# A change to a kernel

A Trainium2 kernel in raw Bass. Each change is traced through the code before it is run; then its result is given, and at the end why.

## The inputs

From the reference program:

~~~python
kernel_name = 'mk_perceiver_d2_seqx_r2_5acb4f'
~~~

The reference program's inputs, by name, type and shape:

~~~text
x: float32 [32, 32, 512]
ctx_1024: float32 [32, 257, 512]
L0_xattn_Wq: float32 [512, 512]
L0_xattn_bq: float32 [512]
L0_xattn_Wk: float32 [512, 512]
L0_xattn_bk: float32 [512]
L0_xattn_Wv: float32 [512, 512]
L0_xattn_bv: float32 [512]
L0_xattn_Wo: float32 [512, 512]
L0_xattn_bo: float32 [512]
L0_attn_Wq: float32 [512, 512]
L0_attn_Wk: float32 [512, 512]
L0_attn_Wv: float32 [512, 512]
L0_attn_gate_w: float32 [512, 512]
L0_attn_gate_b: float32 [512]
L0_attn_p_w: float32 [512, 512]
L0_attn_p_b: float32 [512]
L0_attn_out_w: float32 [512, 512]
L0_attn_out_b: float32 [512]
L0_attn_clock_w: float32 [512, 16]
L0_attn_clock_b: float32 [16]
L0_attn_ln1_g: float32 [512]
L0_attn_ln1_b: float32 [512]
L0_attn_ln2_g: float32 [512]
L0_attn_ln2_b: float32 [512]
L0_attn_mlp_w1: float32 [512, 2048]
L0_attn_mlp_b1: float32 [2048]
L0_attn_mlp_w2: float32 [2048, 512]
L0_attn_mlp_b2: float32 [512]
L0_ffn_Wg: float32 [512, 2048]
L0_ffn_bg: float32 [2048]
L0_ffn_Wu: float32 [512, 2048]
L0_ffn_bu: float32 [2048]
L0_ffn_Wd: float32 [2048, 512]
L0_ffn_bd: float32 [512]
L0_ffn_Wq: float32 [512, 512]
L0_ffn_keys: float32 [4, 64, 2, 64]
L0_ffn_down_embed: float32 [2048, 512]
L0_ffn_up_embed: float32 [2048, 512]
L1_xattn_ln_g: float32 [512]
L1_xattn_ln_b: float32 [512]
L1_xattn_Wq: float32 [512, 1024]
L1_xattn_Wkv: float32 [512, 2048]
L1_xattn_Wm: float32 [512, 1024]
L1_xattn_Wo: float32 [1024, 512]
L1_xattn_bo: float32 [512]
L1_attn_A: float32 [128]
L1_attn_Wb: float32 [512, 128]
L1_attn_bb: float32 [128]
L1_attn_Wc: float32 [128, 512]
L1_attn_bc: float32 [512]
L1_attn_Wd: float32 [512, 512]
L1_attn_bd: float32 [512]
L1_attn_Wdelta: float32 [512, 128]
L1_attn_bdelta: float32 [128]
L1_ffn_fast_b: float32 [16, 16]
L1_ffn_w_fc: float32 [2048, 512]
L1_ffn_w_proj: float32 [512, 2048]
L1_ffn_u: float32 [2048, 16]
L1_ffn_v: float32 [16, 512]
L1_ffn_gate: float32 []
~~~

## The kernel

This version passes the check below. Parts that the changes do not touch are left out, as marked.

~~~python
import numpy as np
import concourse.bass as bass
from concourse import mybir
from contextlib import ExitStack
B, L, D = 32, 32, 512
N = B * L
M = 257
KT_ = D // 128
TT = N // 128
C2 = N // 512
F = 2048
NQ = F // 512
# ... lines 13 to 17 left out
NCH, CB = N // CT, CT // L
# ... lines 19 to 23 left out
def constant_tables():
    p = np.arange(128)
    tabs = {}
    tabs["ident"] = np.eye(128)
    l = np.arange(32)
    f = np.concatenate([np.arange(17), np.arange(1, 16)])
    ang = 2 * np.pi * np.outer(l, f) / 32
    base = np.where(np.arange(32)[None, :] < 17, np.cos(ang), np.sin(ang))
    tabs["dft"] = np.kron(np.eye(4), base)
# ... lines 33 to 40 stand in the diff
        rot[i + 1, i] = 1.0
    tabs["rot"] = rot.T
    fr = np.exp(-np.arange(16, dtype=np.float32) * np.float32(np.log(10000.0) / 16))
    th = (np.arange(32, dtype=np.float32)[None, :] * fr[:, None]).astype(np.float32)
    tabs["cos"] = np.cos(th)[(p % 32) // 2]
    tabs["sin"] = np.sin(th)[(p % 32) // 2]
    tabs["causal"] = np.where(p[:, None] % 32 <= np.arange(32)[None, :], 0.0, -2.0 ** 99)
    tabs["iota"] = np.tile(np.arange(64.0), (128, 1))
    tabs["rank"] = np.tile(np.arange(8.0) - 8.0, (128, 1))
    dc = np.zeros((128, 128))
    dc[0, ::32] = 32.0
    dc[32, ::32] = 32.0
    tabs["dc"] = dc
    ex = np.zeros((128, 512))
    for c in range(512):
        ex[c // 32, c] = 1.0
    tabs["expand"] = ex
    tabs["eps"] = np.full((128, 1), EPS)
    tabs["eps2"] = np.full((128, 1), EPS * EPS)
    tabs["one"] = np.full((128, 1), 1.0)
    return {k: v.astype(np.float32) for k, v in tabs.items()}
TABLES = constant_tables()
TABLE_AT, at = {}, 0
for _k, _v in TABLES.items():
# ... lines 65 to 77 left out
def perceiver(nc, dram, out):
# ... lines 79 to 84 left out
    with ctx:
# ... lines 86 to 91 left out
        def tab(name, rows=128):
            a, n = TABLE_AT[name]
            return consts[0:rows, a:a + n]
# ... lines 95 to 97 left out
        XT = sb("XT", [128, 4, N])
# ... lines 99 to 103 left out
        last_raw = tab("rot").rearrange("p (k b) -> p k b", k=4)
        PIECES = 8
        with ExitStack() as until_last:
            def shared(name, shape):
                return until_last.enter_context(nc.sbuf_tensor(name, shape, f32))
            Y = shared("Y", [128, 4, N])
            XN = shared("XN", [128, 4, N])
            H = shared("H", [128, 2, 4, N])
# ... lines 112 to 118 left out
        with ExitStack() as until_last:
            def part(name, shape):
                return until_last.enter_context(nc.sbuf_tensor(name, shape, f32r))
            y_low = part("y_low", [128, 4, N])
            y_high = part("y_high", [128, 4, N])
            hid_high, hid_low = part("hid_high", [128, 4, N]), part("hid_low", [128, 4, N])
# ... lines 125 to 127 left out
            xn_high, xn_low = part("xn_high", [128, 4, N]), part("xn_low", [128, 4, N])
        with ExitStack() as until_last:
# ... lines 130 to 139 left out
            dx_high = shared_r("dx_high", [128, 4, N])
            over(1192)
            cth = shared_r("cth", [128, 4, 2, 256])
        with ExitStack() as until_last:
            over(28672 + N)
            z2_parts = until_last.enter_context(nc.sbuf_tensor("z2_parts", [128, N], f32r))
            over(9280 - 2 * N)
# ... lines 147 to 189 left out
        act_bank_full, act_bank_free = sem("act_bank_full"), sem("act_bank_free")
        dve_bank_full, dve_bank_free = sem("dve_bank_full"), sem("dve_bank_free")
# ... lines 192 to 207 left out
        S = {n: sem(n) for n in (
            "b_ckln", "b_clock", "b_gsp", "b_gcs", "b_gcp", "b_pdif", "b_pexp", "b_sq", "b_rn", "b_cos",
# ... lines 210 to 269 left out
        D_FIRST = len(loads)
# ... lines 271 to 287 left out
            Y[:, :, :].rearrange("p a b -> p (a b)").rearrange("p (t d) -> p t d", t=8)
        ctxT32 = Y
        VA = H[:, 0].rearrange("p a b -> p (a b)").rearrange("p (t d) -> p t d", t=8)
        bias_raw = RA["bias"][0:33]
        def first_high_of(i):
            return first_high[:, i] if i < 2 else late_high[:, i - 2]
# ... lines 294 to 300 stand in the diff
                     ("t8", (PH, 8)), ("na", (PH, 8)), ("z", (1, 4)), ("rz", (1, 4)), ("ge", (PH, 8)), ("rs", (PH, 8)),
                     ("sd", (8, 64)), ("sel", (PH, 64))])
        RT = RC
        CWQ = XN[:, 2:4].rearrange("p a b -> p (a b)").rearrange("p (k n) -> p k n", k=4)
        hid_raw = R[:, 16384:16384 + 1024].rearrange("p (i n) -> p i n", i=2)
        SJ = [H[:, 0], H[:, 1], XN]
# ... lines 307 to 310 left out
        last_rows = R[:, 9248:10272]
        RDm = region([("m256", (8, 32))], base=R[:, 14400:15592], limit=1192)
        RDa = region([("p", (4, 612)), ("kv", (2, 8, 64))], base=arena[:, 2:4, :, :].rearrange("p s a b -> p (s a b)"), limit=4096)
        XNf = XN[:, :, :].rearrange("p a b -> p (a b)")
        RDx = region([("o", (8, CT)), ("q", (2, 8, 64)), ("ptail", (1, 512)), ("aot", (2, 256))], base=XNf, limit=4096)
# ... lines 316 to 322 stand in the diff
        ct = H[:, 0, 0:2, :].rearrange("p k (b m) -> p (k b m)", b=2).rearrange("p (k b m) -> p k b m", k=4, b=2)
        ct_first = arena[:, 3, :, :].rearrange("p k (b m) -> p k b m", b=2)
        def batch_keys(bb):
            keys = kts[bb // 2 % 2].rearrange("p o i m -> p o (i m)")
            return keys[:, :, 289 * (bb % 2):289 * (bb % 2) + 289]
        def probs(bb, g, a, n):
            at_ = 320 * (bb % 2) + (a + 33 if bb % 2 else a)
            return RDa["p"][:, g, at_:at_ + n]
        tail = RD["tail"].rearrange("p o (i m) -> p o i m", i=2)
        RE = region([("dl", (1, N)), ("bb", (1, N)), ("z", (2, N)), ("t", (2, N)), ("reset", (1, N)), ("hh", (1, N)),
                     ("wc", (1, 512))])
        RE["sh"] = R[:, 13544:13544 + N].rearrange("p (b l) -> p b l", l=L)
        RF = region([("z", (1, N)), ("z2", (1, N)), ("r", (4, 512))])
# ... lines 336 to 339 left out
        e_delta_b = H[:, 0, 2, :].rearrange("p (k n) -> p k n", k=4)
        e_d = H[:, 0, 0:2, :].rearrange("p a b -> p (a b)").rearrange("p (k n) -> p k n", k=4)
        up_raw = [H[:, 1, 0:2, :].rearrange("p a b -> p (a b)").rearrange("p (k n) -> p k n", k=4),
                  H[:, 1, 2:4, :].rearrange("p a b -> p (a b)").rearrange("p (k n) -> p k n", k=4),
# ... lines 344 to 358 left out
        LNS = [dict(src=XT, dst=XN, z=rows(RB["ot"]), double=True, plain=True, g="L0_attn_ln1_g", b="L0_attn_ln1_b"),
               dict(src=Y, dst=XN, z=R[:, 8192:12288].rearrange("p (t d) -> p t d", t=TT), double=False, plain=False,
                    g="L0_attn_ln2_g", b="L0_attn_ln2_b"),
               dict(src=XT, dst=Y, z=rows(H[:, 1]), double=False, plain=False, g=None, b=None),
# ... lines 363 to 365 left out
               dict(src=XT, dst=None, z=rows(H[:, 0]), double=False, plain=False, g=None, b=None)]
        def normed(eng, l, c):
            eng.wait_ge(act_bank_free, UA.at[("feat", l, c, 3)] + 1)
        def b1_order(j):
            return [(o, c) for c in range(C2) for o in range(4)] if j == 0 else [(o, c) for o in range(4) for c in range(C2)]
        def ch(c):
            return slice(512 * c, 512 * c + 512)
        def cs(cc):
            return slice(CT * cc, CT * cc + CT)
        def tl(t):
            return slice(128 * t, 128 * t + 128)
        block = ctx.enter_context(nc.Block())
        @block.tensor
        def _(pe):
            stage = [0]
            mm = nc.tensor.matmul
# ... lines 382 to 385 left out
            def open_act(key):
                u = UA.new(key)
                if u >= 4:
                    pe.wait_ge(act_bank_free, u - 3)
                return UA.banks[u % 4]
            def open_dve(key):
                u = UV.new(key)
                if u >= 4:
                    pe.wait_ge(dve_bank_free, u - 3)
                return UV.banks[u % 4]
            def on_act(key):
                pe.wait_ge(act_bank_free, UA.at[key] + 1)
# ... lines 398 to 405 left out
            def linear(bank, w, cols_, x, xc, more=False):
                for k in range(4):
                    last = mm(bank, w[:, k, cols_], x[:, k, xc], start=(k == 0), stop=(k == 3 and not more))
                return last
            def token_rows(l, c):
                for t in range(4 * c, 4 * c + 4):
                    b = open_dve(("lt", l, t))
# ... lines 413 to 429 left out
            for t in range(TT):
                b = open_act(("ldk", t))
                for k in range(4):
                    last = mm(b[:, tl(k)], ctm[:, t, tl(k)], tab("dft"), start=True, stop=True)
                last.then_inc(act_bank_full, 1)
            for t in range(TT):
                pe.wait_ge(xn_tile, t + 1)
                b = open_dve(("ldq", t))
                for k in range(4):
                    last = mm(b[:, tl(k)], xtm[:, t, tl(k)], tab("dft"), start=True, stop=True)
# ... lines 440 to 442 left out
            for t in range(TT):
                on_dve(("ldq", t))
                for i, (name, high, low) in enumerate((("qf", lq_high, lq_low), ("kf", lk_high, lk_low))):
                    pe.wait_ge(S["a_wlo"], i + 1)
                    b = open_dve((name, t)) if i else open_act((name, t))
                    mm(b[:, :], dc_r[:, :], bias_parts[:, i, :], start=True, stop=False)
# ... lines 449 to 461 left out
            b = open_dve("corr")
            mm(b[0:32, 0:32], RA["cx"].rearrange("p a b -> p (a b)"), tab("corr"), start=True, stop=True
# ... lines 464 to 469 left out
            for c in range(C2):
                for k in range(4):
                    b = open_act(("agg", c, k))
                    for t in range(4 * c, 4 * c + 4):
                        last = mm(b[:, tl(t % 4)], VA[:, t, tl(k)], RA["mt"][:, t, :], start=True, stop=True)
                    last.then_inc(act_bank_full, 1)
            pe.wait_ge(S["a_wlo"], 4)
            for c in range(C2):
                on_act(("agg", c, 3))
                for o in range(4):
                    b = open_dve(("ao", o, c))
# ... lines 481 to 494 left out
            for c in range(C2):
# ... lines 496 to 498 left out
                for k in range(4):
                    last = mm(b[0:16, :], RB["cw"][:, k, :], XN[:, k, ch(c)], start=(k == 0), stop=(k == 3))
# ... lines 501 to 505 left out
            def clocks(o):
                pe.wait_ge(S["b_clock"], C2)
                for c in range(C2):
                    b = open_dve(("ck", o, c))
                    mm(b[:, :], tab("expand", 16)[:, tl(o)], RB["ck"][0:16, 0, ch(c)], start=True, stop=True
                       ).then_inc(dve_bank_full, 1)
            def rotations(o):
                for i, w in enumerate(("bq", "bk")):
                    for c in range(C2):
                        on_act((w, o, c))
                        b = open_dve(("r" + w, o, c))
                        mm(b[:, :], tab("rot"), H[:, 0, i, ch(c)], start=True, stop=True).then_inc(dve_bank_full, 1)
# ... lines 518 to 537 stand in the diff
                    for h in range(4):
                        hp = slice(32 * h, 32 * h + 32)
                        mm(heads[h][32 * i:32 * i + 32, 0:256].rearrange("p (x n) -> p x n", x=TT), tab("ident")[hp, hp],
                           tab("causal")[hp, :].unsqueeze(1).to_broadcast([32, TT, 32]), start=True, stop=False,
                           tile_position=(32 * h, 32 * i), skip_group_check=True)
                for tt in range(TT):
                    if tt % 4 == 0:
                        on_dve(("n", o, 1, tt // 4))
                    for i in range(4):
                        tok = slice(128 * tt + 32 * i, 128 * tt + 32 * i + 32)
                        for h in range(4):
                            hp = slice(32 * h, 32 * h + 32)
                            last = mm(heads[h][32 * i:32 * i + 32, 32 * tt:32 * tt + 32], H[hp, 0, 1, tok], H[hp, 0, 0, tok],
                                      start=False, stop=(tt == TT - 1), tile_position=(32 * h, 32 * i), skip_group_check=True)
                            if tt == TT - 1 and i == 3:
                                last.then_inc(act_bank_full, 1)
            def values(o):
                for u in range(4):
                    on_act(("s", o, 3))
                    b = open_dve(("pv", o, u))
                    for t in range(2):
                        tt = 2 * u + t
                        for h in range(4):
                            for i in range(4):
                                r = slice(32 * i, 32 * i + 32)
                                last = mm(b[r, 33 * (4 * t + h):33 * (4 * t + h) + 33], RB["p"][r, h, 32 * tt:32 * tt + 32],
                                          RB["v"][r, tt, 4 * o + h, :], start=True, stop=True, tile_position=(32 * i, 32 * i))
                    last.then_inc(dve_bank_full, 1)
            def turn(o):
                on_dve(("pv", o, 3))
                for hf in range(2):
                    b = open_act(("turn", o, hf))
                    for t in range(4):
                        last = nc.tensor.transpose(b[:, tl(t)], RB["out"][:, 4 * hf + t, :], tab("ident"))
# ... lines 572 to 578 left out
            for t in range(TT):
                b = open_act(("v", t))
                for k in range(4):
                    last = mm(b[:, :], XN[:, k, tl(t)], W("bv")[:, k, :], start=(k == 0), stop=(k == 3))
# ... lines 583 to 589 left out
            for o in range(4):
                if o < 3:
                    project(o + 1, ("bp",))
                    clocks(o + 1)
                scores(o)
                if o:
                    turn(o - 1)
                if o < 3:
# ... lines 598 to 606 stand in the diff
                free_after_act(w)
            turn(3)
            weight("bo")
            on_act(("turn", 3, 1))
            for o in range(4):
                for c in range(C2):
                    b = open_dve(("bo", o, c))
                    linear(b[:, :], W("bo"), tl(o), RB["ot"], ch(c)).then_inc(dve_bank_full, 1)
# ... lines 615 to 619 left out
            def split_linear(b, name, o, high, low, c):
                n = piece_no[(name, o)]
                pe.wait_ge(S["w_low"], n + 1)
                for k in range(4):
                    wh, wl = piece_high[:, n % PIECES, k, :], piece_low[:, n % PIECES, k, :]
                    for i, (w_, x_) in enumerate(((wh, high), (wh, low), (wl, high))):
                        last = mm(b[:, :], w_, x_[:, k, ch(c)], start=(k == 0 and i == 0), stop=(k == 3 and i == 2))
                return last
            def down(name, j, ready, first):
                for c in range(C2):
                    pe.wait_ge(ready, first + 8 * j + (4 * c + 4 if (name, j) == ("b2", 0) else 7 + c))
                    for o in range(4):
                        b = open_dve((name, j, c, o))
# ... lines 633 to 658 left out
            for t in range(TT):
                b = open_act(("sim", t))
                for j in range(4):
                    last = mm(b[:, tl(j)], H[:, 0, j, tl(t)], RC["kb"][:, j, :], start=True, stop=True)
                last.then_inc(act_bank_full, 1)
            pe.wait_ge(S["x_low"], 2 * C2)
            for j in range(NQ):
                for o in range(4):
                    for c in range(C2):
                        b = open_act(("cg", j, o, c))
                        split_linear(b, ("cg", j), o, y_high, y_low, c).then_inc(act_bank_full, 1)
                        b = open_dve(("cu", j, o, c))
# ... lines 671 to 685 left out
            def factor_rows(n):
                j, t = n // TT, n % TT
                pe.wait_ge(S["c_p"], n + 1)
                b = open_dve(("pt", j, t))
                for e in range(4):
                    last = nc.tensor.transpose(b[:, tl(e)], RC["pj"][:, t % 2, tl(e)], tab("ident"))
# ... lines 692 to 738 left out
                    last = nc.tensor.transpose(b[:, 32 * o:32 * o + 32], last_rows[0:32, tl(o)], tab("ident", 32)[:, 0:32])
# ... lines 740 to 766 left out
            def attention_scores(bb):
                tk = slice(32 * (bb % 2), 32 * (bb % 2) + 32)
                for half in range(2):
                    two = [open_act(("sc", bb, 2 * half + par)) for par in range(2)]
# ... lines 771 to 789 left out
                        last = nc.tensor.transpose(b[:, tl(g)], probs(bb, g, 128 * blk, 128), tab("ident"))
# ... lines 791 to 796 left out
            def weighted(bb):
# ... lines 798 to 800 left out
                def part(lhs, rhs, first, row, stop):
                    for g in range(4):
                        for c in range(4):
                            a = 128 * (4 * (g // 2) + c) + 64 * (g % 2)
                            last = mm(b[32 * c:32 * c + 32, 64 * g:64 * g + 64], lhs[:, 128 * g + 32 * c:128 * g + 32 * c + 32],
                                      rhs[:, a:a + 64], start=(first and g == 0), stop=stop, tile_position=(row, 32 * c),
                                      skip_group_check=True)
# ... lines 808 to 927 left out
            def low_rank_mix(c):
                on_act(("z", c))
                b = open_act(("z2", c))
                mm(b[0:LR, :], FB, RF["z"][0:16, 0, ch(c)], start=True, stop=True).then_inc(act_bank_full, 1)
# ... lines 932 to 972 left out
            def step(ins):
                ins.then_inc(step_sem, 1)
                steps[0] += 1
                eng.wait_ge(step_sem, steps[0])
# ... lines 977 to 980 left out
        def _(act):
            end_stage, step = common(act, act_step)
            fn = nc.scalar.activation
            def unit(key):
                u = UA.at[key]
                act.wait_ge(act_bank_full, u + 1)
                return UA.banks[u % 4]
            def copy_out(dst, src):
                fn(dst, src, ACT.Copy).then_inc(act_bank_free, 1)
            def vrow(key):
                act.wait_ge(dve_bank_free, UV.at[key] + 1)
            def warm():
                fn(NS["warm"][:, 0, :], tab("eps"), ACT.Sqrt)
            def deviations(l, c):
# ... lines 995 to 997 left out
                if LNS[l]["plain"]:
                    fn(NS["std1"][:, 0, tiles], var, ACT.Sqrt, bias=tab("eps"))
                if LNS[l]["double"]:
                    last = fn(NS["std"][:, 0, tiles], var, ACT.Sqrt, bias=tab("eps2"), scale=1.0 + EPS)
                else:
                    last = fn(NS["std"][:, 0, tiles], var, ACT.Sqrt, bias=tab("eps"))
                last.then_inc(n_std, 1)
            def features(l, c, dst=None, key="feat"):
                spec = LNS[l]
                for k in range(4):
                    b = unit((key, l, c, k))
                    x = (spec["dst"] if dst is None else dst)[:, k, ch(c)]
                    if spec["g"] and dst is None:
                        fn(x, b[:, :], ACT.Identity, scale=col(spec["g"], k), bias=col(spec["b"], k)).then_inc(act_bank_free, 1)
# ... lines 1012 to 1025 left out
            fn(dc_r[:, :], tab("dc", 33), ACT.Copy)
# ... lines 1027 to 1030 left out
            fn(small[:, 0:8], RA["mv"][:, :, 1], ACT.Sqrt, bias=tab("eps")).then_inc(a_std, 1)
# ... lines 1032 to 1061 left out
            def gate_half(o, c):
                fn(gate_buf[o % 2][:, ch(c)], unit(("bg", o, c))[:, :], ACT.Identity, bias=col("L0_attn_gate_b", o)
                   ).then_inc(act_bank_free, 1)
            warm()
            deviations(0, 0)
            for c in range(C2):
# ... lines 1068 to 1071 left out
                fn(RB["ck"][0:16, 0, ch(c)], b[0:16, :], ACT.Identity, bias=col("clock_b", 0, 16)).then_inc(act_bank_free, 1)
                gate_half(0, c)
            act.wait_ge(act_bank_free, UA.at[("clock", C2 - 1)] + 1)
            def log1pexp(z, t, done):
                step(fn(t, z, ACT.Abs))
                step(fn(t, t, ACT.Exp, scale=-1.0))
                fn(t, t, ACT.Ln, bias=tab("one")[0:z.shape[0], :]).then_inc(done, 1)
            log1pexp(RB["ck"][0:16, 0, :], RB["t"][0:16, 0, :], S["b_ckln"])
            def gates_in(o):
                if o:
# ... lines 1082 to 1092 stand in the diff
                    fn(p_buf[o % 2][:, ch(c)], b[:, :], ACT.Identity, bias=col("L0_attn_p_b", o)).then_inc(act_bank_free, 1)
            def gates_exp(o):
                act.wait_ge(S["b_gcs"], o + 1)
                fn(gate_buf[o % 2], RB["t"][:, 1, :], ACT.Exp).then_inc(S["b_gcp"], 1)
                act.wait_ge(S["b_pdif"], o + 1)
                fn(p_buf[o % 2], p_buf[o % 2], ACT.Exp).then_inc(S["b_pexp"], 1)
            def queries_keys(o):
                for i, w in enumerate(("bq", "bk")):
                    for c in range(C2):
# ... lines 1102 to 1108 stand in the diff
            gates_in(0)
            powers_in(0)
            gates_exp(0)
            queries_keys(0)
            for t in range(TT):
                b = unit(("v", t))
                copy_out(RB["v"][:, t, :, 0:32], b[:, :].rearrange("p (h n) -> p h n", n=32))
            gates_in(1)
            for c in range(C2):
                features(0, c, Y, "plain")
# ... lines 1119 to 1129 stand in the diff
                    queries_keys(o + 1)
                if o < 2:
                    gates_in(o + 2)
            turned(3)
            end_stage()
# ... lines 1135 to 1147 left out
            for j in range(NQ):
                for i, (o, c) in enumerate(b1_order(j)):
# ... lines 1150 to 1153 left out
                    fn(hid_raw[:, n % 2], b[:, :], ACT.Gelu, bias=col("L0_attn_mlp_b1", 4 * j + o)).then_inc(act_bank_free, 1)
                    act.wait_ge(act_bank_free, UA.at[("b1", j, o, c)] + 1)
# ... lines 1156 to 1167 left out
            for c in range(C2):
# ... lines 1169 to 1171 left out
                for o in range(4):
                    copy_out(H[:, 0, o, ch(c)], unit(("cq", o, c))[:, :])
# ... lines 1174 to 1197 left out
            for j in range(NQ):
                for o in range(4):
                    for c in range(C2):
# ... lines 1201 to 1204 left out
                        fn(RC["s"][:, u % 4, :], b[:, :], ACT.Silu, bias=col("L0_ffn_bg", 4 * j + o)
                           ).then_inc(act_bank_free, 1)
# ... lines 1207 to 1221 left out
            def hidden(j, t):
                b = unit(("ce", j, t))
                fn(SJ[j % 3][:, t % 4, ch(t // 4)], b[:, :], ACT.Silu).then_inc(act_bank_free, 1)
# ... lines 1225 to 1264 left out
            def exponentials(bb):
                for g in range(4):
# ... lines 1267 to 1273 left out
                    fn(RDa["p"][:, g, 320 * (bb % 2):320 * (bb % 2) + 289], b[:, 0:289], ACT.Exp, bias=small[:, 16 + x:17 + x], scale=HD1 ** -0.5,
                       accum_out=small[:, 24 + x:25 + x]).then_inc(act_bank_free, 1)
            def out_rows(pr):
                b = unit(("ot", pr))
                at_ = 64 * (pr % (CB // 2))
# ... lines 1279 to 1331 left out
            fn(small[:, 34:35], small[:, 33:34], ACT.Ln, bias=tab("one")).then_inc(S["e_a"], 1)
            warm()
            deviations(4, 0)
            for c in range(C2):
# ... lines 1336 to 1339 left out
                fn(RE["z"][:, 0, ch(c)], b[:, :], ACT.Identity, bias=col("L1_attn_bdelta")).then_inc(act_bank_free, 1)
            act.wait_ge(act_bank_free, UA.at[("dl", C2 - 1)] + 1)
# ... lines 1342 to 1367 left out
            act.wait_ge(act_bank_free, UA.at[("z2", 0)] + 1)
            copy_out(RF["z"][0:16, 0, ch(1)], unit(("z", 1))[0:16, :])
            low_rank_mix(1)
            act.wait_ge(act_bank_free, UA.at[("z2", 1)] + 1)
            def f_up(j, c):
                if j:
                    act.wait_ge(dve_bank_full, UV.at[("fp", j - 1, c, 3)] + 1)
                for o in range(4):
# ... lines 1376 to 1379 left out
                    fn(RF["r"][:, n % 4, :], b[:, :], ACT.Relu, scale=SCALE["s"][:, 0, 4 * j + o:4 * j + o + 1]
                       ).then_inc(act_bank_free, 1)
                    act.wait_ge(act_bank_free, UA.at[("ff", j, c, o)] + 1)
# ... lines 1383 to 1396 left out
        def _(dve):
            end_stage, step = common(dve, dve_step)
            v = nc.vector
            def unit(key):
                u = UV.at[key]
                dve.wait_ge(dve_bank_full, u + 1)
                return UV.banks[u % 4]
            def on_act(key):
                dve.wait_ge(act_bank_free, UA.at[key] + 1)
# ... lines 1406 to 1431 left out
            def add_to_stream(key, o, c, bias=None):
                b = unit(key)
                x = XT[:, o, ch(c)]
                if bias is None:
                    v.tensor_tensor(x, b[:, :], x, ALU.add).then_inc(dve_bank_free, 1)
                else:
                    v.scalar_tensor_tensor(x, b[:, :], bias, x, ALU.add, ALU.add).then_inc(dve_bank_free, 1)
# ... lines 1439 to 1454 left out
            for t in range(TT):
                dve.wait_ge(S["a_khi"], t + 1)
                b = UA.banks[UA.at[("ldk", t)] % 4]
                v.tensor_tensor(lk_low[:, :, tl(t)], b[:, :].rearrange("p (k n) -> p k n", k=4), lk_high[:, :, tl(t)].bitcast(f32),
                                ALU.subtract).then_inc(act_bank_free, 1)
# ... lines 1460 to 1467 left out
            step(v.reciprocal(small[:, 0:8], small[:, 0:8]))
# ... lines 1469 to 1481 left out
            for t in range(TT):
                on_act(("qf", t))
                b = unit(("kf", t))
                v.tensor_tensor_reduce(out=RA["qs"][:, t % 2, :], in0=RA["qs"][:, t % 2, :], in1=b[:, :], scale=1.0, scalar=0.0,
                                       op0=ALU.mult, op1=ALU.add, accum_out=RA["C"][:, 0, t:t + 1]).then_inc(dve_bank_free, 1)
# ... lines 1487 to 1494 left out
            v.tensor_tensor(RA["cx"], RA["C"][:, 0, :].unsqueeze(2).to_broadcast([128, 8, 4]),
                            tab("own_batch").unsqueeze(1).to_broadcast([128, 8, 4]), ALU.mult).then_inc(cx_ready, 1)
# ... lines 1497 to 1505 left out
            step(v.reciprocal(small[0:32, 9:10], small[0:32, 9:10]))
            step(v.tensor_scalar(e8[:, 0:TOPK], e8[:, 0:TOPK], small[0:32, 9:10], None, ALU.mult))
            eq = RA["eq"][0:32, :, :]
            step(v.tensor_tensor(eq, tab("iota", 32)[:, 0:32].unsqueeze(1).to_broadcast([32, TOPK, 32]),
                                 fi8[:, 0:TOPK].unsqueeze(2).to_broadcast([32, TOPK, 32]), ALU.is_equal))
            step(v.tensor_tensor(eq, eq, e8[:, 0:TOPK].unsqueeze(2).to_broadcast([32, TOPK, 32]), ALU.mult))
            step(v.tensor_reduce(RA["w2"][0:32, 0, :], eq.rearrange("p k t -> p t k"), AX.X, ALU.add))
# ... lines 1513 to 1515 left out
            for c in range(C2):
                for k in range(4):
                    dve.wait_ge(S["a_ahi"], 4 * c + k + 1)
                    b = UA.banks[UA.at[("agg", c, k)] % 4]
                    v.scalar_tensor_tensor(lk_low[:, k, ch(c)], b[:, :], col("L0_xattn_bv", k), lk_high[:, k, ch(c)].bitcast(f32),
                                           ALU.add, ALU.subtract).then_inc(act_bank_free, 1)
# ... lines 1522 to 1527 left out
            reset = RB["reset"]
            v.memset(RB["v"][:, :, :, 32:33], 1.0)
# ... lines 1530 to 1536 left out
            for c in range(C2):
                v.scalar_tensor_tensor(RB["ck"][0:16, 0, ch(c)], RB["ck"][0:16, 0, ch(c)], 0.0, RB["t"][0:16, 0, ch(c)],
                                       ALU.max, ALU.add).then_inc(S["b_clock"], 1)
            pcs, q, k = H[:, 1, 2, :], H[:, 0, 0, :], H[:, 0, 1, :]
            t0, t1 = RB["t"][:, 0, :], RB["t"][:, 1, :]
            byb = dict(l=L)
            rg = RB["rg"][:, 0, :]
# ... lines 1544 to 1550 stand in the diff
                pv3 = p.rearrange("p (b l) -> p b l", **byb)
# ... lines 1552 to 1560 stand in the diff
                    v.tensor_tensor(p[:, ch(c)], b[:, :], p[:, ch(c)], ALU.mult).then_inc(dve_bank_free, 1)
# ... lines 1562 to 1570 stand in the diff
                        b = unit(("r" + w, o, c))
                        v.tensor_tensor(t_[:, ch(c)].rearrange("p (b l) -> p b l", **byb),
                                        b[:, :].rearrange("p (b l) -> p b l", **byb),
                                        tab("sin").unsqueeze(1).to_broadcast([128, 16, L]), ALU.mult).then_inc(dve_bank_free, 1)
                stored(("rbk", o, C2 - 1))
# ... lines 1576 to 1582 stand in the diff
                step(v.tensor_scalar(norms, norms, 1e-12, None, ALU.max))
                v.reciprocal(norms, norms).then_inc(S["b_rn"], 1)
            def spread_norm(o):
                for c in range(C2):
                    for i, x in enumerate((q, k)):
                        b = unit(("n", o, i, c))
                        v.tensor_tensor(x[:, ch(c)], b[:, :], x[:, ch(c)], ALU.mult).then_inc(dve_bank_free, 1)
            def normalise(o):
                for u in range(4):
                    b = unit(("pv", o, u))[:, 0:264].rearrange("p (x n) -> p x n", n=33)
                    den = small[:, 48 + 8 * (u % 2):56 + 8 * (u % 2)]
                    step(v.reciprocal(den, b[:, :, 32]))
                    v.tensor_tensor(RB["out"][:, 2 * u:2 * u + 2, :].rearrange("p t (h n) -> p (t h) n", n=32), b[:, :, 0:32],
                                    den.unsqueeze(2).to_broadcast([128, 8, 32]), ALU.mult).then_inc(dve_bank_free, 1)
# ... lines 1597 to 1608 left out
            for o in range(4):
                for c in range(C2):
                    b = unit(("bo", o, c))
                    v.scalar_tensor_tensor(Y[:, o, ch(c)], b[:, :], col("L0_attn_out_b", o), Y[:, o, ch(c)], ALU.add, ALU.add
# ... lines 1613 to 1626 left out
            step(v.tensor_tensor(XT[:, :, 0:512], XT[:, :, 0:512], Y[:, :, 0:512], ALU.add))
            for n in range(2, 4):
                split_low(n)
            for j in range(NQ):
                for i, (o, c) in enumerate(b1_order(j)):
# ... lines 1632 to 1635 left out
                    if n == 0:
                        inputs_low(1)
                        step(v.tensor_tensor(XT[:, :, 512:1024], XT[:, :, 512:1024], Y[:, :, 512:1024], ALU.add))
# ... lines 1639 to 1649 left out
            v.tensor_copy(iota8, tab("iota").unsqueeze(2).to_broadcast([128, 64, 8]))
            step(v.tensor_copy(rank8[:, 0, :], tab("rank")))
# ... lines 1652 to 1661 left out
            def route_pairs(t):
                v.tensor_copy(keys8, RT["ti"].bitcast(u32))
                step(v.tensor_tensor(RT["cand"].rearrange("p h (a b) -> p h a b", a=8),
                                     RT["tv"][:, 0:4, :].unsqueeze(3).to_broadcast([128, PH, 8, 8]),
                                     RT["tv"][:, 4:8, :].unsqueeze(2).to_broadcast([128, PH, 8, 8]), ALU.add))
# ... lines 1667 to 1672 left out
            def route_chosen(t):
# ... lines 1674 to 1676 left out
                v.tensor_tensor(RT["sd"], RC["sim"][:, t, :].rearrange("p (n k) -> p n k", n=8),
                                RT["tv"][:, :, 0:1].to_broadcast([128, 8, 64]), ALU.subtract).then_inc(S["c_topin"], 1)
# ... lines 1679 to 1747 left out
            for j in range(NQ):
                for o in range(4):
                    for c in range(C2):
# ... lines 1751 to 1753 left out
                        v.scalar_tensor_tensor(RC["s"][:, u % 4, :], b[:, :], col("L0_ffn_bu", 4 * j + o), RC["s"][:, u % 4, :],
                                               ALU.add, ALU.mult).then_inc(dve_bank_free, 1)
# ... lines 1756 to 1815 left out
            def values(bb):
                for blk in range(2):
                    for half in range(2):
                        b = unit(("vt", bb, blk, half))
                        v.tensor_copy(RD["vt"][:, 2 * (bb % 2) + blk, 512 * half:512 * half + 512], b[:, :]).then_inc(dve_bank_free, 1)
# ... lines 1821 to 1891 left out
            v.reciprocal(rs, sc).then_inc(S["f_rs"], 1)
            end_stage()
            def rounded(n, row, after=None):
# ... lines 1895 to 1899 left out
                v.tensor_scalar(w, w, 1.5 * 2.0 ** 23, -1.5 * 2.0 ** 23, ALU.add, ALU.add).then_inc(S["f_round"], 1)
            def rounded_up(n, j):
                row = unit(("rs", j))
                def factors():
                    at_ = slice(512 * j, 512 * j + 512)
                    dve.wait_ge(in_small, 112)
                    v.tensor_tensor(u_row[0:LR], u_raw[0:LR, at_], row[0:LR, :], ALU.mult).then_inc(dve_bank_free, 1)
# ... lines 1907 to 1950 left out
            def inputs_low(c):
                if c:
                    on_act(("z", 0))
                for k in range(4):
                    dve.wait_ge(S["f_yhi"], 4 * c + k + 1)
                    b = UA.banks[UA.at[("feat", 5, c, k)] % 4]
                    v.tensor_tensor(Yl[:, k, ch(c)], b[:, :], Yh[:, k, ch(c)].bitcast(f32), ALU.subtract).then_inc(act_bank_free, 1)
# ... lines 1958 to 1963 left out
            def low_rank():
                for c in range(C2):
                    dve.wait_ge(S["f_zhi"], c + 1)
                    v.scalar_tensor_tensor(Z2[32:48, ch(c)], UA.banks[UA.at[("z2", c)] % 4][32:48, :],
                                           cols[32:48, COLUMN_AT["gate"]:COLUMN_AT["gate"] + 1], Z2[32:48, ch(c)].bitcast(f32),
                                           ALU.mult, ALU.subtract).then_inc(act_bank_free, 1)
# ... lines 1970 to 1994 left out
        def _(pool):
# ... lines 1996 to 2000 left out
            for o in range(4):
                for i, w in enumerate(("bq", "bk")):
                    pool.wait_ge(act_bank_free, UA.at[(w, o, C2 - 1)] + 1)
                    pool.wait_ge(dve_bank_full, UV.at[("r" + w, o, C2 - 1)] + 1)
                    x3 = H[:, 0, i, :].rearrange("p (b l) -> p b l", l=L)
                    g.tensor_tensor(x3, x3, tab("cos").unsqueeze(1).to_broadcast([128, B, L]), ALU.mult).then_inc(S["b_cos"], 1)
# ... lines 2007 to 2019 left out
            pool.wait_ge(act_bank_free, UA.at["m256"] + 1)
# ... lines 2021 to 2042 left out
        def _(sp):
            slot_last = {}
            def load(i):
                name, s_, src = loads[i]
                if s_ in slot_last:
                    sem_, val = released[slot_last[s_]]
# ... lines 2049 to 2052 left out
                sp.dma_start(dst, src).then_inc(slot_full[s_], 16)
# ... lines 2054 to 2084 left out
            sp.dma_start(RB["cw"], dram["L0_attn_clock_w"].rearrange("(k p) n -> p k n", p=128)).then_inc(in_small, 16)
# ... lines 2086 to 2099 left out
            two = dram["ctxT"].rearrange("(k p) (b m) -> p k b m", p=128, m=M)
            def load_ct(pr, dst):
                for i in range(2):
                    sp.dma_start(dst[:, :, i, :], two[:, :, 2 * pr + i, 0:256]).then_inc(S["d_ct"], 16)
# ... lines 2104 to 2122 left out
            at_ = D_FIRST + 4
            for g_, name in enumerate(GROUPS):
                load(at_ + g_)
                w, half = name
                sp.wait_ge(act_bank_free, UA.at[(w, half, 3, C2 - 1)] + 1)
# ... lines 2128 to 2178 left out
def layouts(inputs):
    a = {k: np.ascontiguousarray(v) for k, v in inputs.items()}
    got = {k: a[k] for k in _PLAIN}
# ... lines 2182 to 2184 left out
    heads = a["ctx_1024"][:, 0:L, :].reshape(N, D)
# ... lines 2186 to 2191 left out
    for name, n in COLUMNS:
        at_ = COLUMN_AT[name]
# ... lines 2194 to 2222 left out
def kernel(**inputs):
# ... lines 2224 to 2228 left out
    dram = {k: nc.dram_tensor(f"in_{k}", v.shape, f32, kind="ExternalInput").ap() for k, v in arrays.items()}
    dram["scratch"] = nc.dram_tensor("scratch", (32, 2048), f32).ap()
    dram["spill"] = nc.dram_tensor("spill", (len(GROUPS), PAIRS, 128, 256), f32).ap()
# ... lines 2232 to 2235 left out
~~~

## The check

Each version is built for the chip and then run in the instruction-level simulator with its race detector on. The run must end, and the outputs must be finite and agree with the reference within bounds. A version can fail by a data race, a semaphore race, a deadlock, NaN or inf, wrong values, a read of memory that it has not written, or a refusal by the build. The simulator fills memory that was never written with NaN and refuses most reads of bytes that still belong to an earlier tile.

## Change 1, to the kernel above

~~~diff
--- before.py
+++ after.py
@@ -33,8 +33,7 @@
     wf = np.where((f == 0) | (f == 16), 1.0, 2.0)
     tabs["corr"] = np.tile((base * wf[None, :]).T / (32 * 512), (4, 1))
     tabs["own_batch"] = (p[:, None] // 32 == np.arange(4)[None, :]) * 1.0
-    tabs["head_sum"] = (p[:, None] // 32 == np.arange(32)[None, :]) * 1.0
-    tabs["head_spread"] = (p[:, None] % 32 == p[None, :] // 32) * 1.0
+    tabs["head_sum"] = (p[:, None] // 32 == np.arange(60)[None, :] - 28) * 1.0
     rot = np.zeros((128, 128))
     for i in range(0, 128, 2):
         rot[i, i + 1] = -1.0
@@ -294,7 +293,7 @@
         NS = region([("st", (TT, 6)), ("mv", (TT, 2)), ("std", (1, TT)), ("std1", (1, TT)), ("ratio", (1, TT)), ("warm", (1, 1))],
                     base=moments, limit=96)
         RB = region([("v", (8, 16, 33)), ("ot", (4, N)), ("reset", (1, N)), ("ck", (1, N)), ("p", (4, 256)), ("p2", (1, N)),
-                     ("out", (8, 128)), ("rg", (1, N)), ("cw", (4, 16)), ("t", (2, N)), ("pm", (1, 32))])
+                     ("out", (8, 128)), ("rg", (1, N)), ("cw", (4, 16)), ("t", (2, N)), ("pm", (1, 32)), ("lg", (1, N))])
         RC = region([("sim", (8, 512)), ("kb", (4, 128)), ("Tx", (8, PH, 32)), ("Ex", (8, PH, 32)), ("Ry", (8, PH, 64)),
                      ("Ey", (8, PH, 64)), ("eq", (1, 2048)), ("s", (4, 512)), ("xv", (1, 8)),
                      ("pj", (2, 512)), ("tv", (8, 8)), ("ti", (8, 8)), ("cand", (PH, 64)), ("rep", (PH, 64)),
@@ -316,7 +315,7 @@
         OUT1 = RDx["o"]
         stage_out = [R[:, 5152:5152 + 4096].rearrange("p (b o t) -> p b o t", b=PAIRS, o=4),
                      XNf.rearrange("p (b o t) -> p b o t", b=PAIRS, o=4)]
-        norms = H[:, 0, 2, 0:512]
+        norms = H[:, 0, 2, 0:64]
         gate_buf, p_buf = [H[:, 1, 0, :], H[:, 1, 3, :]], [H[:, 1, 1, :], RB["p2"][:, 0, :]]
         EE = [RC["sim"][:, 0:4].rearrange("p t n -> p (t n)"), RC["sim"][:, 4:8].rearrange("p t n -> p (t n)"),
               RC["s"].rearrange("p t n -> p (t n)")]
@@ -518,20 +517,25 @@
             def norm_sums(o):
                 pe.wait_ge(S["b_sq"], 4 * (o + 1))
                 b = open_act(("n", o))
-                for i in range(2):
-                    for c in range(C2):
-                        j = 32 * (2 * i + c)
-                        last = mm(b[j:j + 32, :], tab("head_sum"), H[:, 0, 2 + i, ch(c)], start=True, stop=True,
-                                  tile_position=(0, j))
+                for s_ in range(8):
+                    for i in range(2):
+                        for c in range(C2):
+                            j = 32 * (2 * i + c)
+                            at_ = 512 * c + 64 * s_
+                            last = mm(b[j:j + 32, 0:64], tab("head_sum")[:, 28 - 4 * s_:60 - 4 * s_], H[:, 0, 2 + i, at_:at_ + 64],
+                                      start=(s_ == 0), stop=(s_ == 7), tile_position=(0, j), skip_group_check=True)
                 last.then_inc(act_bank_full, 1)
             def norm_spread(o):
                 pe.wait_ge(S["b_rn"], o + 1)
                 for c in range(C2):
-                    for i in range(2):
-                        j = 32 * (2 * i + c)
-                        b = open_dve(("n", o, i, c))
-                        mm(b[:, :], tab("head_spread")[j:j + 32, :], norms[j:j + 32, :], start=True, stop=True,
-                           tile_position=(j, 0)).then_inc(dve_bank_full, 1)
+                    two = [open_dve(("n", o, i, c)) for i in range(2)]
+                    for s_ in range(8):
+                        for i in range(2):
+                            j = 32 * (2 * i + c)
+                            heads = tab("ident")[j:j + 32, j + 4 * s_:j + 4 * s_ + 4].unsqueeze(2).to_broadcast([32, 4, 32])
+                            last = mm(two[i][:, 64 * s_:64 * s_ + 64], heads, norms[j:j + 32, :], start=True, stop=True, tile_position=(j, 0))
+                            if s_ == 7:
+                                last.then_inc(dve_bank_full, 1)
             def scores(o):
                 heads = [open_act(("s", o, h)) for h in range(4)]
                 for i in range(4):
@@ -598,9 +602,9 @@
                     project(o + 1, ("bq", "bk"))
                     rotations(o + 1)
                     norm_sums(o + 1)
-                values(o)
                 if o < 2:
                     project(o + 2, ("bg",))
+                values(o)
                 if o < 3:
                     norm_spread(o + 1)
             for w in ("bq", "bk", "bg", "bp"):
@@ -1082,11 +1086,9 @@
                     for c in range(C2):
                         gate_half(o, c)
                 act.wait_ge(act_bank_free, UA.at[("bg", o, C2 - 1)] + 1)
-                if o == 0:
-                    act.wait_ge(S["b_clock"], C2)
-                else:
-                    act.wait_ge(S["b_rn"], o)
-                log1pexp(gate_buf[o % 2], RB["t"][:, 0, :], S["b_gsp"])
+                if o:
+                    act.wait_ge(S["b_gcs"], o)
+                log1pexp(gate_buf[o % 2], RB["lg"][:, 0, :], S["b_gsp"])
             def powers_in(o):
                 for c in range(C2):
                     b = unit(("bp", o, c))
@@ -1102,7 +1104,7 @@
                         b = unit((w, o, c))
                         fn(H[:, 0, 2 + i, ch(c)], b[:, :], ACT.Square).then_inc(S["b_sq"], 1)
                         copy_out(H[:, 0, i, ch(c)], b[:, :])
-                fn(norms, unit(("n", o))[:, :], ACT.Sqrt).then_inc(act_bank_free, 1)
+                fn(norms, unit(("n", o))[:, 0:64], ACT.Sqrt).then_inc(act_bank_free, 1)
             def turned(o):
                 for hf in range(2):
                     copy_out(RB["ot"][:, o, ch(hf)], unit(("turn", o, hf))[:, :])
@@ -1119,11 +1121,10 @@
             for o in range(4):
                 if o < 3:
                     powers_in(o + 1)
+                    gates_exp(o + 1)
                 for h in range(4):
                     b = unit(("s", o, h))
                     fn(RB["p"][:, h, :], b[:, 0:256], ACT.Exp, scale=32 ** -0.5).then_inc(act_bank_free, 1)
-                if o < 3:
-                    gates_exp(o + 1)
                 if o:
                     turned(o - 1)
                 if o < 3:
@@ -1544,7 +1545,7 @@
             def gates(o):
                 g, p = gate_buf[o % 2], p_buf[o % 2]
                 dve.wait_ge(S["b_gsp"], o + 1)
-                step(v.scalar_tensor_tensor(t0, g, 0.0, t0, ALU.max, ALU.add))
+                step(v.scalar_tensor_tensor(t0, g, 0.0, RB["lg"][:, 0, :], ALU.max, ALU.add))
                 step(v.tensor_tensor_scan(t1, reset[:, 0, :], t0, 0.0, ALU.mult, ALU.subtract))
                 v.tensor_scalar(t1, t1, -60.0, 50.0, ALU.max, ALU.min).then_inc(S["b_gcs"], 1)
                 on_act(("bp", o, C2 - 1))
@@ -1552,9 +1553,6 @@
                 step(v.tensor_reduce(RB["pm"][:, 0, :], pv3, AX.X, ALU.max))
                 v.tensor_tensor(pv3, pv3, RB["pm"][:, 0, :].unsqueeze(2).to_broadcast([128, B, L]), ALU.subtract
                                 ).then_inc(S["b_pdif"], 1)
-                dve.wait_ge(S["b_gcp"], o + 1)
-                step(v.tensor_scalar(rg, g, 1e-8, None, ALU.add))
-                step(v.reciprocal(rg, rg))
                 dve.wait_ge(S["b_pexp"], o + 1)
                 for c in range(C2):
                     b = unit(("ck", o, c))
@@ -1562,9 +1560,14 @@
                 stored(("ck", o, C2 - 1))
                 step(v.tensor_tensor_scan(pcs, reset[:, 0, :], p, 0.0, ALU.mult, ALU.add))
                 step(v.tensor_scalar(pcs, pcs, 1e-8, None, ALU.add))
-                step(v.reciprocal(pcs, pcs))
-                v.tensor_tensor(pcs, g, pcs, ALU.mult)
-                step(v.tensor_tensor(p, p, rg, ALU.mult))
+                dve.wait_ge(S["b_gcp"], o + 1)
+                step(v.scalar_tensor_tensor(rg, g, 1e-8, pcs, ALU.add, ALU.mult))
+                step(v.reciprocal(rg, rg))
+                step(v.tensor_tensor(pcs, pcs, rg, ALU.mult))
+                step(v.scalar_tensor_tensor(rg, g, 1e-8, rg, ALU.add, ALU.mult))
+                v.tensor_tensor(p, p, pcs, ALU.mult)
+                dve.wait_ge(S["b_gcp"], o + 1)
+                step(v.tensor_tensor(rg, g, rg, ALU.mult))
             def rotate(o):
                 for w, t_ in (("bq", t0), ("bk", t1)):
                     for c in range(C2):
@@ -1576,7 +1579,7 @@
                 dve.wait_ge(S["b_cos"], 2 * (o + 1))
                 v.tensor_tensor(q, q, t0, ALU.add)
                 step(v.tensor_tensor(k, k, t1, ALU.add))
-                v.tensor_tensor(q, q, pcs, ALU.mult)
+                v.tensor_tensor(q, q, rg, ALU.mult)
                 step(v.tensor_tensor(k, k, p_buf[o % 2], ALU.mult))
             def norm(o):
                 on_act(("n", o))
~~~

### Trace

1. Hunks in order.
 - Tables: `head_sum` goes to 60 columns and `head_spread` goes.
 - `RB` gains `lg` (1,N).
 - `norms` shrinks to 64 columns.
 - PE `norm_sums`: 32 matmuls accumulate in columns 0:64 of one bank. PE `norm_spread`: 8 narrow matmuls per bank, with `ident` broadcast as weights.
 - PE loop: `project(o + 2, ("bg",))` moves before `values(o)`.
 - ACT `gates_in`: waits on `b_clock`/`b_rn` become one on `b_gcs`, and the scratch becomes `lg`. Sqrt covers 64 columns. `gates_exp(o + 1)` moves before the score exponentials.
 - DVE `gates`: reads `lg`, one reciprocal, result in `rg`. `rotate` multiplies q by `rg`.

2. `head_sum` algebra. Column x is one where p//32 = x-28. The slice `28 - 4*s_:60 - 4*s_` puts head h at output column 4s+h. s=0 takes 28:60, s=3 takes 16:48, s=7 takes 0:32, all inside 60. Row j+4s+h then holds the sum of head h over tokens 512c+64s to +63. The other 28 rows of each s add zero.

3. Does `start=(s_ == 0)` erase a neighbour? Each (i,c) writes its own 32-partition quadrant: j = 0, 32, 64, 96. The Trainium skill's PSUM page gives the region cleared as bank × written quadrants, so the four starts at s=0 touch only their own quadrant, and s=1..7 add to set bits. All 128 rows × 64 columns are written before Sqrt reads `[:, 0:64]`. The increment sits on the last matmul, and matmuls complete in program order.

4. `norm_spread`. Weight column m=32h+n is `ident[j+r, j+4s+h]`, one at r=4s+h. Output partition m, columns 64s..64s+63, gets `norms[j+4s+h, 0:64]`, which is head h at the right tokens. s=7 ends at column 512. Highest weight column: j=96, s=7 gives 124:128, in range. K is 32 at partitions j, matching `tile_position=(j, 0)`; M is 4×32=128. Each repeated start clears bits only, and nothing is accumulated, so earlier 64-column pieces keep their data.

5. Can two row tiles collide in one bank? For c=0 the alternating tiles are rows 0 and 64, in `two[0]` and `two[1]`, two different banks. c=1 takes the next two units, rows 32 and 96, also other banks. Each bank sees one row tile. `open_dve` waits `u - 3` before reuse. Key order (i=0, i=1 per c) is unchanged, and the increment at s=7 comes for i=0 first, matching `spread_norm`. Whether the builder accepts a three-dimensional stationary AP is not printed. Its free size is 128 with steps 1 and 0, and an operand is encoded as step/count pairs, so nothing shown forbids it.

6. Space. `RB`: v 4224, ot 4096, reset 1024, ck 1024, p 1024, p2 1024, out 1024, rg 1024, cw 64, t 2048, pm 32 = 16608; with `lg` 17632 floats. `RC` from its printed entries with PH=4 comes to 17424, and `hid_raw` ends at 17408, so R is known to reach about there. The declaration of R is left out; 208 floats past `RC` cannot be decided. `consts` shrinks by 100 columns.

7. `lg` ownership. The ACT chain Abs, Exp, Ln writes it before `b_gsp`; DVE waits `b_gsp >= o+1` and reads. The rewrite for o waits `b_gcs >= o`, raised by the clamp of gates(o-1), which follows the stepped read of `lg`. o=1 needs 1, o=3 needs 3. Other users of those bytes in this stage do not appear in the printed lines.

8. Removed waits. `b_clock` protected `t[0:16, 0]`, read by the clock add while ACT rewrote it. ACT no longer writes t0 in the gates' `log1pexp`; DVE writes it, in gates(0), behind its own clock reads on its strict FIFO, after `b_gsp`. `b_rn` protected t0 against rotate(o-1). That reader is now on the same engine as the writer, and `step(v.tensor_tensor(k, k, t1, ALU.add))` waits after the q add. Does ACT's write of squares over `norms` lose its order? bq(o+1) is projected after `scores(o)`, which waits for `("n", o, 1, ...)`, hence after PE has read `norms`.

9. Does moving bg let `gate_half(o + 2)` overwrite `gate_buf[o%2]` too early? For o=0: PE issues bg(2) after scores(0), which waited on_dve ("n",0,1,·). That unit is freed by spread_norm(0), after rotate(0) read `rg`, after the stepped `rg = g*rg`. The same holds for bg(3) with gates(1). The buffer is free.

10. Bank order. PE's ACT units per trip: bp(o+1), s(o) ×4, turn(o-1), bq/bk(o+1), n(o+1), bg(o+2). ACT consumes powers_in, scores, turned, queries_keys, gates_in: the same order. `values` uses only DVE units, so its move past bg permutes neither sequence.

11. Can the earlier `gates_exp(o + 1)` deadlock? It waits `b_gcs` and `b_pdif` at o+2. DVE gates(1) needs lg(1), done by gates_in(1); bp(1), just freed by powers_in(1); and ck(1), issued before scores(0). None needs s(0). At o=1 DVE reaches gates(2) after pv(0) and n(1), which depend on s(0), already exponentiated in the previous trip. The DVE loop lines are left out, but the unit sequence ck(o+1), r(o+1), pv(o), n(o+1) puts gates(o+1) before pv(o). No cycle appears.

12. Exp reads t1 while DVE may move on. rotate writes t1 only after gates' `dve.wait_ge(S["b_gcp"], o + 1)`. Exp's write of `gate_buf` follows DVE's read through `b_gcs`.

13. Arithmetic. a=g+1e-8, c=cumsum+1e-8. rg=ac, then 1/(ac); pcs=c·rg=1/a; rg=a·rg=1/c; p=p/a; rg=g/c. This equals the old pair. t1 is a negative running sum clamped to -60, so a lies between 1e-8 and about 1; ac ≥ 1e-16 and its reciprocal ≤ 1e16, finite in fp32. Each producer of the next operand is stepped. The unstepped `p` product has stepped operations behind it before k reads p, and it reads a stepped pcs.

14. Weighing. Synchronisation, layout and algebra close on the printed lines. The riskiest new access is the rewrite of `lg`, closed by `act.wait_ge(S["b_gcs"], o)`. What remains is R's size and the builder's view of the broadcast weights. The forecast is a pass.

Verdict before the run: it passes the check (chance of passing: 80 in 100).

### Result

The version was refused by the build.

~~~text
AssertionError: matmul: the stationary operand (lhsT) lowers to [[1291, 32], [1, 4], [0, 32]], which must be a [K, M] pattern with exactly one free dimension (got 3 dims including the partition dim); slice or rearrange lhsT so its free dims merge (the compiler back end: "RHS AP can only have one free dimension")
  line 2236, in kernel: perceiver(nc, dram, out)
  line 377, in perceiver: @block.tensor
  line 593, in _: norm_spread(0)
  line 536, in norm_spread: last = mm(two[i][:, 64 * s_:64 * s_ + 64], heads, norms[j:j + 32, :], start=True, stop=True, tile_position=(j, 0))
~~~

## Trying a fix

The message refuses the stationary operand of `norm_spread(0)`: `[[1291, 32], [1, 4], [0, 32]]` has partition stride 1291 and count 32, then two free dimensions, 4 neighbouring columns and 32 repeats at step 0. They come from `tab("ident")[j:j + 32, j + 4 * s_:j + 4 * s_ + 4].unsqueeze(2).to_broadcast([32, 4, 32])`, which change 1 added. Steps 1 and 0 cannot merge, and lhsT may have one free dimension. A repair must give the same 32h+n columns in one-dimensional operands. A full one-hot table would take 1024 columns in `consts`, whose room is not printed. One matmul per head needs a single `ident` column repeated 32 times, and writes its own quadrant through tile (j, 32h). No other printed stationary operand has two free dimensions.

~~~diff
--- before.py
+++ after.py
@@ -533,6 +533,9 @@
                         for i in range(2):
                             j = 32 * (2 * i + c)
-                            heads = tab("ident")[j:j + 32, j + 4 * s_:j + 4 * s_ + 4].unsqueeze(2).to_broadcast([32, 4, 32])
-                            last = mm(two[i][:, 64 * s_:64 * s_ + 64], heads, norms[j:j + 32, :], start=True, stop=True, tile_position=(j, 0))
+                            for h in range(4):
+                                at_ = j + 4 * s_ + h
+                                last = mm(two[i][32 * h:32 * h + 32, 64 * s_:64 * s_ + 64],
+                                          tab("ident")[j:j + 32, at_:at_ + 1].to_broadcast([32, 32]), norms[j:j + 32, :],
+                                          start=True, stop=True, tile_position=(j, 32 * h))
                             if s_ == 7:
                                 last.then_inc(dve_bank_full, 1)
~~~

The operand becomes 32 partitions with one free dimension, step 0 and count 32. Its column is at most 96+28+3 = 127. Each of the four outputs lies in its own quadrant, and each bank still sees one row tile. The increment stays on the last matmul of each unit, so counts are unchanged, and no space is added. The risks are a refusal of step 0 in a stationary operand and a fault in the ACT or DVE code that the refusal hid. A pass is more likely. Chance of passing: 76 in 100.

The patched version failed with a data race.

~~~text
RaceCondition: Single-core race (core 0)
WRITE(R) without proper synchronization with prior op READ(R) which is DVE instruction #135, but this WRITE is only synchronized with DVE instructions through #126.
Prior Instruction I-17009 : DVE TensorScalarPtr wait:S[b_ckln]>=1 out=[dt.float32@R_set+9344:[[18048, 16], [1, 512]]] in=[dt.float32@R_set+9344:[[18048, 16], [1, 512]], 0, dt.float32@R_set+14528:[[18048, 16], [1, 512]]] op0=AluOpType.max reverse0=False op1=AluOpType.add reverse1=False apply_transpose=False is_tensor_scalar_addr=False is_scalar_tensor_tensor=True is_tensor_tensor_scan=False negate_second_output=False  update:S[b_clock]++1
[cut]
~~~

### A second try, on top of the first

The first try's cause is gone: the build passes and a race that the refusal hid shows. DVE #135 is a clock add; its READ at R+14528 is `RB["t"][0:16, 0]`. The message is cut before the writer. By the printed lines it is the `t0` write in `gates(0)`, since ACT now writes `lg`, at 16608. DVE queue order does not satisfy the detector. Before change 1, ACT waited for `b_clock` before raising `b_gsp`, so the write was ordered through ACT; now `b_gsp` and earlier steps likely order it only through #126. The removal of `act.wait_ge(S["b_clock"], C2)` set it off. A repair has to order both adds before `t0` is written. The wait returns on ACT, where its removal also dropped ACT's order after DVE; later rounds keep `b_gcs`, backed by stepped DVE operations.

~~~diff
--- before.py
+++ after.py
@@ -1090,5 +1090,7 @@
                         gate_half(o, c)
                 act.wait_ge(act_bank_free, UA.at[("bg", o, C2 - 1)] + 1)
-                if o:
+                if o == 0:
+                    act.wait_ge(S["b_clock"], C2)
+                else:
                     act.wait_ge(S["b_gcs"], o)
                 log1pexp(gate_buf[o % 2], RB["lg"][:, 0, :], S["b_gsp"])
~~~

`b_clock` at 2 counts both clock adds, and `gates_in(0)` then raises `b_gsp`, for which DVE waits before writing `t0`. The kernel before change 1 had this wait at the same place, so it adds no cycle. In later rounds the unstepped read of `t0` has the stepped k add behind it, as the `rg` and `pcs` reads have stepped operations behind them. The risk is a further race beyond this point, in the moved `gates_exp` or the reused `rg`. A pass is likely. Chance of passing: 77 in 100.

The patched version passed the check.

The patched version passed in the simulator and was not run on a chip. The wait cures the race but adds more order than `t0` needs. ACT's chain into `lg` in the first round cannot overlap the clock adds, an overlap that change 1 opened. `dve.wait_ge(S["b_clock"], C2)` before the `t0` write would order that pair alone. "A repair must give the same 32h+n columns" holds for this eight-piece layout. The moved `gates_exp` was not tested alone.

## Why change 1 failed

Two faults stood in change 1. For the first, the rule comes from the build's message: a stationary operand has exactly one free dimension. Adjacent free dims of several elements each, as the 4 and 32 here, merge only if the outer step equals the inner step times the inner count. Here that product is 0 × 32 = 0 while the outer step is 1, so two remain, whatever their product of 128. Repeating a single column leaves one free dim at step 0, which the build accepts. Before the change the weights were the plain table slice `tab("head_spread")[j:j + 32, :]`.

For the second, the rule comes from the race detector: here the write has to be ordered by a wait or an explicit drain after the earlier read of the same bytes, although both run on DVE. The message is cut before the writer, so that the writer is DVE's `t0` write is inferred from the printed lines; the passing run with the wait back agrees. The old ACT wait on `b_clock`, followed by `b_gsp`, gave that order.

The trace in hindsight. Step 5 met the exact operand and closed it wrongly: "Its free size is 128 with steps 1 and 0, and an operand is encoded as step/count pairs, so nothing shown forbids it." The general encoding was taken to hold for the weights, and the absence of a printed rule was counted as permission. Step 4 checked the values, the column range, K and the count of 128, but not the number of free dims. Step 14 still listed the builder's view of the broadcast weights as open, yet it named the rewrite of `lg` as the riskiest new access and forecast a pass. Its claim that synchronisation and layout "close on the printed lines" was false, for it rested on steps 5 and 8.

The printed code gave a sign. Broadcast views such as `tab("causal")[hp, :].unsqueeze(1).to_broadcast([32, TT, 32])` stand in the moving position, while the stationary `RA["cx"].rearrange("p a b -> p (a b)")` is flattened first.

Step 8 named the second pair, DVE's overwrite of `t0` after its clock reads, and closed it by the engine's "strict FIFO" and `b_gsp`. The detector refused that order. Once ACT no longer waited for `b_clock`, `b_gsp` did not carry the clock adds. The same-engine hazard that the Trainium skill's VectorE page reports as measured is a read after a write; this pair is a write after a read, and no run on a chip tests it.

The sums in steps 2 and 6 recount correctly. The race message prints a row step of 18048 for `R_set`, so the 17632 floats of step 6 fit.

To carry over. When a change gives a matmul a broadcast or multi-dimensional stationary operand, write out its lowered step and count pairs and check that the free dims merge into one. A broadcast that is accepted as the moving operand does not show that it is legal as lhsT. When a wait is removed, list every pair that it ordered through another engine, and give each a semaphore path; queue order on one engine may not satisfy the race detector.
